# A change to a kernel

A Trainium2 kernel in Tile for eight cores. Each change is traced through the code before it is run; then its result is given, and at the end why.

## The inputs

From the reference program:

~~~python
kernel_name = 'mk_macaron_d1_jaxref_r8_24dc01'
~~~

The reference program's inputs, by name, type and shape, before any split over the cores:

~~~text
L0_attn_x: bfloat16 [4, 512, 128]
L0_attn_Wk: bfloat16 [128, 128]
L0_attn_Wq: bfloat16 [128, 128]
L0_attn_Wv: bfloat16 [128, 128]
L0_attn_Wa: bfloat16 [128, 128]
L0_attn_Wb: bfloat16 [128, 128]
L0_ffn_Wqkv: bfloat16 [6, 128, 3072]
L0_ffn_q_scale: bfloat16 [6, 64]
L0_ffn_k_scale: bfloat16 [6, 64]
L0_ffn_Wo: bfloat16 [6, 1024, 128]
L0_ffn_ln_g: bfloat16 [6, 128]
L0_ffn_ln_b: bfloat16 [6, 128]
L0_ffn_W1: bfloat16 [6, 128, 682]
L0_ffn_b1: bfloat16 [6, 682]
L0_ffn_W2: bfloat16 [6, 341, 128]
L0_ffn_b2: bfloat16 [6, 128]
~~~

## The kernel

This version passes the check below.

~~~python
import numpy as np
import ml_dtypes
import concourse.bass as bass
from concourse import mybir
BF = mybir.dt.bfloat16
F32 = mybir.dt.float32
AF = mybir.ActivationFunctionType
OP = mybir.AluOpType
AX = mybir.AxisListType
BFN = ml_dtypes.bfloat16
DEPTH = 6
NH = 34
MB = 162
EXP_SET = "natural_log_exp_and_others"
GELU_SET = "gelu_and_others"
GROUPS = [list(range(8))]
def input_shard_spec():
    return {"L0_attn_x": (("core_a", "core_b"), None, None)}
def _tables():
    half = np.arange(0, 64, 2, dtype=np.float64)
    inv_freq = 1.0 / 10000.0 ** (half / 64)
    base = (half + 0.4 * 64) / (1.4 * 64)
    def rot(pos, inv, mul):
        m = np.zeros((64, 64))
        th = pos * inv_freq
        sc = base ** (pos / 16.0)
        sc = (1.0 / sc if inv else sc) * mul
        i = np.arange(32)
        m[i, i] = np.cos(th) * sc
        m[i, i + 32] = -np.sin(th) * sc
        m[i + 32, i + 32] = np.cos(th) * sc
        m[i + 32, i] = np.sin(th) * sc
        out = np.zeros((128, 128))
        out[:64, :64] = m.T
        out[64:, 64:] = m.T
        return out
    rope = np.zeros((2, 128, 32, 128))
    for p in range(32):
        rope[0, :, p, :] = rot(p, False, 8.0)
        rope[1, :, p, :] = rot(p, True, 1.0)
    t = {"rope": rope.reshape(2, 128, 32 * 128).astype(BFN)}
    NEG = -1e30
    i = np.arange(32)[:, None]
    j = np.arange(32)[None, :]
    prev = np.where(j >= i, 0.0, NEG)
    own = np.where(j <= i, 0.0, NEG)
    ms = np.zeros((2, 128, 64))
    for par in range(2):
        for w in range(4):
            pv = np.full((32, 32), NEG) if (par == 0 and w == 0) else prev
            ms[par, w * 32:(w + 1) * 32, :32] = pv
            ms[par, w * 32:(w + 1) * 32, 32:] = own
    t["pt"] = ms.astype(BFN)
    t["flag"] = np.stack([np.zeros((128, 1)), np.ones((128, 1))]).astype(np.float32)
    sel = np.zeros((128, 8, 32))
    for b in range(8):
        for e in range(2):
            sel[e * 64:(e + 1) * 64, b, 2 * b + e] = 1.0
    selT = np.zeros((128, 2, 8, 128))
    for b in range(8):
        for e in range(2):
            selT[2 * b + e, 0, b, e * 64:(e + 1) * 64] = 1.0
            selT[32 + 2 * b + e, 1, b, e * 64:(e + 1) * 64] = 1.0
    oneh = np.zeros((128, 4, MB))
    for i in range(4):
        oneh[i, i, :] = 1.0
    cen = np.eye(128) - 1.0 / 128
    one = np.full((128, 128), 1.0 / 128)
    t["csta"] = np.concatenate([np.eye(128), cen, one, sel.reshape(128, 256), rot(-32, True, 1.0)], axis=1).astype(BFN)
    t["cstb"] = np.concatenate([selT.reshape(128, 2048), oneh.reshape(128, 4 * MB)], axis=1).astype(BFN)
    t["cstf"] = np.concatenate([np.eye(128), cen, one], axis=1).astype(np.float32)
    return t
def kernel(tc, ins, outs):
    nc = tc.nc
    out = outs[0]
    tb = {k: nc.inline_tensor(v, name="tbl_" + k) for k, v in _tables().items()}
    pid = nc.partition_id()
    par = pid % 2
    ACT, DVE, PE = mybir.EngineType.Activation, mybir.EngineType.DVE, mybir.EngineType.PE
    from contextlib import ExitStack
    with ExitStack() as es:
        cp = es.enter_context(tc.tile_pool(name="const", bufs=1))
        wk = es.enter_context(tc.tile_pool(name="work", bufs=2))
        st = es.enter_context(tc.tile_pool(name="state", bufs=2))
        ps = es.enter_context(tc.tile_pool(name="psb", bufs=3, space=bass.MemoryType.PSUM))
        pss = es.enter_context(tc.tile_pool(name="pss", bufs=2, space=bass.MemoryType.PSUM))
        def big():
            return ps.tile([128, 1024], F32, name="big")
        def sm():
            return pss.tile([128, 512], F32, name="sm")
        x_in = ins["L0_attn_x"]
        xr = x_in[0]
        xt = cp.tile([128, 2, 128], BF, name="xt")
        xh = cp.tile([NH, 128], BF, name="xh")
        csta = cp.tile([128, 128 * 4 + 256], BF, name="csta")
        cstb = cp.tile([128, 2048 + 4 * MB], BF, name="cstb")
        cstf = cp.tile([128, 384], F32, name="cstf")
        flag = cp.tile([128, 1], F32, name="flag")
        ptab0 = cp.tile([128, 64], BF, name="ptab0")
        ptab1 = cp.tile([128, 64], BF, name="ptab1")
        wp = es.enter_context(tc.tile_pool(name="wq", bufs=3))
        wq_tiles = []
        def load_wq(k):
            if k < 2 * DEPTH:
                t_ = wp.tile([128, 3072], BF, name="wqkv")
                nc.sync.dma_start(out=t_[:], in_=ins["L0_ffn_Wqkv"][k % DEPTH])
                wq_tiles.append(t_)
        rope = [cp.tile([128, 32, 128], BF, name=f"rope{i}") for i in range(2)]
        w1 = [cp.tile([128, 682], BF, name=f"w1_{l}") for l in range(DEPTH)]
        wo = [cp.tile([128, 8, 128], BF, name=f"wo{l}") for l in range(DEPTH)]
        w2 = [cp.tile([114, 3, 128], BF, name=f"w2_{l}") for l in range(DEPTH)]
        vrow = cp.tile([24, 128], BF, name="vrow")
        btab = cp.tile([128, DEPTH, 2, 128], BF, name="btab")
        b2t = cp.tile([128, DEPTH, 128], BF, name="b2t")
        nc.vector.memset(btab[:], 0.0)
        nc.vector.memset(b2t[:], 0.0)
        nc.sync.dma_start(out=xt[:], in_=xr[bass.ds(par * 256, 256), :].rearrange("(t p) d -> p t d", p=128))
        nc.sync.dma_start(out=xh[:], in_=xr[bass.ds(par * 222, NH), :])
        nc.sync.dma_start(out=csta[:], in_=tb["csta"][:])
        nc.scalar.dma_start(out=vrow[0:6, 0:64], in_=ins["L0_ffn_q_scale"][:, :])
        nc.scalar.dma_start(out=vrow[0:6, 64:128], in_=ins["L0_ffn_q_scale"][:, :])
        nc.scalar.dma_start(out=vrow[6:12, 0:64], in_=ins["L0_ffn_k_scale"][:, :])
        nc.scalar.dma_start(out=vrow[6:12, 64:128], in_=ins["L0_ffn_k_scale"][:, :])
        nc.scalar.dma_start(out=vrow[12:18, :], in_=ins["L0_ffn_ln_g"][:, :])
        nc.scalar.dma_start(out=vrow[18:24, :], in_=ins["L0_ffn_ln_b"][:, :])
        nc.sync.dma_start(out=cstf[:], in_=tb["cstf"][:])
        nc.sync.dma_start(out=flag[:], in_=tb["flag"][bass.ds(par, 1)].rearrange("o p c -> (o p) c"))
        load_wq(0)
        nc.sync.dma_start(out=cstb[:], in_=tb["cstb"][:])
        for i in (1, 0):
            nc.sync.dma_start(out=rope[i][:], in_=tb["rope"][i].rearrange("p (a b) -> p a b", b=128))
        nc.sync.dma_start(out=ptab0[:], in_=tb["pt"][bass.ds(par, 1)].rearrange("o p c -> (o p) c"))
        nc.sync.dma_start(out=ptab1[:], in_=tb["pt"][1])
        for i, r0 in enumerate((0, 114, 227)):
            nc.gpsimd.dma_start(out=btab[i:i + 1, :, :, 0:114], in_=ins["L0_ffn_b1"][:, :].rearrange("l (h f) -> l h f", h=2)[:, :, r0:r0 + 114].unsqueeze(0))
        nc.gpsimd.dma_start(out=b2t[3:4, :, :], in_=ins["L0_ffn_b2"][:, :].unsqueeze(0))
        load_wq(1)
        for l in range(DEPTH):
            nc.sync.dma_start(out=wo[l][:], in_=ins["L0_ffn_Wo"][l].rearrange("(b p) m -> p b m", p=128))
            nc.sync.dma_start(out=w1[l][:], in_=ins["L0_ffn_W1"][l])
            for i, r0 in enumerate((0, 114, 227)):
                nc.sync.dma_start(out=w2[l][:, i, :], in_=ins["L0_ffn_W2"][l][r0:r0 + 114, :])
        wat = {}
        for k in ("Wk", "Wq", "Wv", "Wa", "Wb"):
            wat[k] = cp.tile([128, 128], BF, name="at_" + k)
            nc.sync.dma_start(out=wat[k][:], in_=ins["L0_attn_" + k][:, :])
        ident = csta[:, 0:128]
        cen = csta[:, 128:256]
        onesd = csta[:, 256:384]
        shift = csta[:, 640:768]
        sel = csta[:, 384:640].rearrange("p (b m) -> p b m", b=8)
        selT = cstb[:, 0:2048].rearrange("p (k b m) -> p k b m", k=2, b=8)
        oneh = cstb[:, 2048:2048 + 4 * MB].rearrange("p (l m) -> p l m", l=4)
        identf = cstf[:, 0:128]
        cenf = cstf[:, 128:256]
        onesf = cstf[:, 256:384]
        epsn = cp.tile([128, 1], F32, name="epsn")
        nc.vector.memset(epsn[:], 1e-5)
        lnb8 = cp.tile([128, 1], F32, name="lnb8")
        nc.vector.memset(lnb8[:], float(8.0 * np.log(2.0)))
        rrt = [cp.tile([128, 160], BF, name=f"rr{t}") for t in range(2)]
        sqq1 = cp.tile([128, 8, 160], BF, name="sqq1")
        for t in range(2):
            nc.vector.memset(rrt[t][:], 0.0)
        nc.vector.memset(sqq1[:], 0.0)
        qsf = cp.tile([128, 2, DEPTH], F32, name="qsf")
        qinv = cp.tile([128, 2, DEPTH], F32, name="qinv")
        tmpq = cp.tile([128, 2, DEPTH], F32, name="tmpq")
        selq = cp.tile([128, 2, DEPTH, 8, 32], BF, name="selq")
        lng = cp.tile([128, 2, DEPTH], F32, name="lng")
        lnbz = cp.tile([128, DEPTH, 3, 32], BF, name="lnbz")
        nc.vector.memset(lnbz[:], 0.0)
        def prep_vec():
            vp = pss.tile([128, 1024], BF, name="smt", tag="sm")
            nc.tensor.transpose(vp[:, 0:24], vrow[:], ident[0:24, 0:24])
            nc.vector.tensor_copy(qsf[:].rearrange("p a l -> p (a l)"), vp[:, 0:12])
            nc.vector.tensor_copy(lng[:].rearrange("p a l -> p (a l)"), vp[:, 12:24])
            nc.vector.tensor_tensor(tmpq[:], qsf[:], qsf[:], OP.mult)
            nc.vector.tensor_scalar(tmpq[:], tmpq[:], float(2.0 ** -80), float(2.0 ** -39), OP.is_lt, OP.mult)
            nc.vector.tensor_tensor(qsf[:], qsf[:], tmpq[:], OP.add)
            nc.vector.tensor_tensor(tmpq[:], qsf[:], qsf[:], OP.mult)
            nc.vector.reciprocal(qinv[:], tmpq[:])
        def prep_lnb():
            for i in range(3):
                nc.vector.tensor_copy(lnbz[:, :, i, i], lng[:, 1, :])
        def prep_sel(l):
            for i in range(2):
                nc.vector.tensor_scalar(selq[:, i, l], sel, qinv[:, i, l:l + 1], None, OP.mult)
        def prep_ffn(l):
            bp = sm()
            for h in range(2):
                for i, r0 in enumerate((0, 114, 227)):
                    nc.tensor.matmul(bp[0:32, h * 128:h * 128 + 114], lnbz[:, l, i, :], w1[l][:, h * 341 + r0:h * 341 + r0 + 114], start=(i == 0), stop=(i == 2))
            bv = btab[0:3, l, :, 0:114]
            nc.vector.tensor_tensor(bv, bv, bp[0:3, 0:256].rearrange("p (h f) -> p h f", h=2)[:, :, 0:114], OP.add)
            nc.vector.tensor_scalar(w1[l][:], w1[l][:], lng[:, 0, l:l + 1], None, OP.mult)
            nc.vector.memset(w2[l][0:1, 2, :], 0.0)
        XF = cp.tile([128, 290], F32, name="XF")
        def load_x():
            tp = pss.tile([128, 1024], BF, name="smt", tag="sm")
            nc.tensor.transpose(tp[:, 0:NH], xh[:], ident[0:NH, 0:NH])
            nc.tensor.transpose(tp[:, NH:NH + 128], xt[:, 0, :], ident)
            nc.tensor.transpose(tp[:, NH + 128:NH + 256], xt[:, 1, :], ident)
            nc.vector.tensor_copy(XF[:], tp[:, 0:290])
        def rstd_of(var_ps, n, tag):
            pool = cp if tag == "m" else wk
            lv = pool.tile([128, n], F32, name="lv" + tag, tag="lv" + tag)
            nc.scalar.activation(lv[:], var_ps, AF.Ln, bias=epsn[:])
            rs = pool.tile([128, n], F32, name="rs" + tag, tag="rs" + tag)
            nc.scalar.activation(rs[:], lv[:], AF.Exp, scale=-0.5)
            return rs
        def ln_fm(dst, src, n, fill=None):
            xc = sm()
            vp = xc[:, 256:256 + n] if n <= 256 else sm()[:, 0:n]
            nc.tensor.matmul(xc[:, 0:n], cenf, src, start=True, stop=True)
            if fill:
                warm(*fill)
            sq = cp.tile([128, 290], F32, name="lnsq", tag="lnsq")
            nc.scalar.activation(sq[:, 0:n], xc[:, 0:n], AF.Square)
            nc.tensor.matmul(vp, onesf, sq[:, 0:n], start=True, stop=True)
            if fill:
                warm(*fill)
            lv = cp.tile([128, 290], F32, name="lvm", tag="lvm")
            nc.scalar.activation(lv[:, 0:n], vp, AF.Ln, bias=epsn[:])
            rs = cp.tile([128, 290], F32, name="rsm", tag="rsm")
            nc.scalar.activation(rs[:, 0:n], lv[:, 0:n], AF.Exp, scale=-0.5)
            nc.vector.tensor_tensor(dst, xc[:, 0:n], rs[:, 0:n], OP.mult)
        wf = {k: cp.tile([128, 128], F32, name="atf_" + k) for k in wat}
        t1 = cp.tile([128, 128], F32, name="t1")
        G = cp.tile([128, 128], F32, name="G")
        wbT = cp.tile([128, 128], F32, name="wbT")
        Hm = cp.tile([128, 128], BF, name="Hm")
        def prep_att(step):
            if step == 1:
                for k in wat:
                    nc.vector.tensor_copy(wf[k][:], wat[k][:])
                return
            p = sm()
            if step == 2:
                nc.tensor.matmul(p[:, 0:128], wf["Wa"][:], wf["Wq"][:], start=True, stop=True)
                nc.tensor.transpose(p[:, 128:256], wf["Wb"][:], identf)
                nc.vector.tensor_copy(t1[:], p[:, 0:128])
                nc.vector.tensor_copy(wbT[:], p[:, 128:256])
            elif step == 3:
                nc.tensor.matmul(p[:, 0:128], wf["Wk"][:], t1[:], start=True, stop=True)
                nc.tensor.matmul(p[:, 128:256], wf["Wv"][:], wbT[:], start=True, stop=True)
                nc.vector.tensor_copy(G[:], p[:, 0:128])
                nc.vector.tensor_copy(Hm[:], p[:, 128:256])
        def warm(dst, n):
            for _ in range(n):
                nc.tensor.matmul(dst, ident, cstb[:, 0:512], start=True, stop=True)
        class Tile_:
            def __init__(self, t, l, X, Xm, Xn, sh):
                self.hp, self.Ob = None, None
                self.t, self.l, self.X, self.Xm, self.Xn, self.sh = t, l, X, Xm, Xn, sh
                self.w = wq_tiles[sh["k"]]
                self.nk = 160 if t else 128
                self.k0 = 128 * t
                self.ko = 32 if t else 0
            def K(self):
                xs, rawk, w, l = self.sh["xs"], self.sh["rawk"], self.w, self.l
                pk = big()
                c0 = self.k0 + self.ko
                if self.t and self.l > 0:
                    warm(pk[:, 0:512], 1)
                for b in range(8):
                    nc.tensor.matmul(pk[:, b * 128:(b + 1) * 128], w[:, 1024 + b * 128:1024 + (b + 1) * 128], xs[:, c0:c0 + 128], start=True, stop=True)
                if self.t:
                    ph = sm()
                    for b in range(8):
                        nc.tensor.matmul(ph[:, b * 32:(b + 1) * 32], w[:, 1024 + b * 128:1024 + (b + 1) * 128], xs[:, 128:160], start=True, stop=True)
                nc.scalar.activation(rawk[:, :, c0:c0 + 128], pk[:].rearrange("p (b c) -> p b c", b=8), AF.Identity, scale=qsf[:, 1, l:l + 1])
                if self.t:
                    nc.vector.tensor_scalar(rawk[:, :, 128:160], ph[:, 0:256].rearrange("p (b c) -> p b c", b=8), qsf[:, 1, l:l + 1], None, OP.mult)
            def SK(self):
                rawk, sqk, l, nk = self.sh["rawk"], self.sh["sqk"], self.l, self.nk
                a, e = self.k0, self.k0 + nk
                nc.vector.tensor_tensor(sqk[:, :, a:e], rawk[:, :, a:e], rawk[:, :, a:e], OP.mult)
            def NK(self):
                rawk, sqk, l, nk = self.sh["rawk"], self.sh["sqk"], self.l, self.nk
                a, e = self.k0, self.k0 + nk
                self.n2 = sm()
                for b in range(8):
                    nc.tensor.matmul(self.n2[32:64, 0:nk], selq[:, 1, l, b, :], sqk[:, b, a:e], start=(b == 0), stop=(b == 7))
            def Q(self):
                xs, w, l = self.sh["xs"], self.w, self.l
                m0 = 32 + 128 * self.t
                p = big()
                for b in range(8):
                    nc.tensor.matmul(p[:, b * 128:(b + 1) * 128], w[:, b * 128:(b + 1) * 128], xs[:, m0:m0 + 128], start=True, stop=True)
                self.rawq = wk.tile([128, 8, 128], BF, name="rawq")
                nc.scalar.activation(self.rawq[:].rearrange("p b c -> p (b c)"), p[:], AF.Identity, scale=qsf[:, 0, l:l + 1])
            def SQ(self):
                l, nk, rawq = self.l, self.nk, self.rawq
                if self.t:
                    sqq = sqq1
                    nc.vector.tensor_tensor(sqq1[:, :, 32:160], rawq[:], rawq[:], OP.mult)
                else:
                    sqq = wk.tile([128, 8, 128], BF, name="sqq0", bufs=1)
                    nc.vector.tensor_tensor(sqq[:], rawq[:], rawq[:], OP.mult)
                self.sqq = sqq
            def NQ(self):
                l, nk, sqq = self.l, self.nk, self.sqq
                for b in range(8):
                    nc.tensor.matmul(self.n2[0:32, 0:nk], selq[:, 0, l, b, :], sqq[:, b, :], start=(b == 0), stop=(b == 7))
                self.nf = wk.tile([64, 160], F32, name="nf")
                nc.vector.tensor_scalar(self.nf[:, 0:nk], self.n2[0:64, 0:nk], 1e-24, None, OP.max)
            def NR(self):
                nk = self.nk
                lnn = wk.tile([64, 160], F32, name="lnn")
                nc.scalar.activation(lnn[:, 0:nk], self.nf[:, 0:nk], AF.Ln, scale=65536.0)
                nc.scalar.activation(rrt[self.t][0:64, 0:nk], lnn[:, 0:nk], AF.Exp, bias=lnb8[0:64], scale=-0.5)
            def VM(self, hh):
                if hh == 0:
                    self.v2 = wk.tile([128, 4, 512], BF, name="v2")
                    self.vp = {}
                xs, w = self.sh["xs"], self.w
                p = self.vp[hh] = big()
                for wl in (2 * hh, 2 * hh + 1):
                    g = 4 * self.t + wl
                    for e in range(2):
                        wv = w[:, 2048:3072].rearrange("p (b f) -> p b f", f=128)[:, :, e * 64:(e + 1) * 64]
                        nc.tensor.matmul(p[e * 64:(e + 1) * 64, (wl % 2) * 512:(wl % 2) * 512 + 512], xs[:, g * 32:g * 32 + 64], wv, start=True, stop=True)
            def VE(self, hh):
                nc.scalar.activation(self.v2[:, 2 * hh:2 * hh + 2, :], self.vp[hh][:].rearrange("p (a b) -> p a b", a=2), AF.Copy)
            def PF(self):
                if self.sh["k"] < DEPTH:
                    if self.l == 0:
                        prep_lnb()
                    prep_ffn(self.l)
                    if 1 <= self.l <= 3:
                        prep_att(self.l)
            def OW(self, n):
                if self.Ob is None:
                    self.Ob = big()
                warm(self.Ob[:, 0:512], n)
            def GA(self):
                self.hp = big()
            def GX(self, n):
                warm(self.hp[:, 0:512], n)
            def HK(self):
                rawk, rr = self.sh["rawk"], rrt[self.t]
                c0 = self.k0 + self.ko
                if self.t:
                    ph = sm()
                    for b in range(8):
                        nc.tensor.matmul(ph[:, b * 32:(b + 1) * 32], selT[:, 1, b, :], rr[:, 0:32], start=True, stop=True)
                    rh = rawk[:, :, 128:160]
                    nc.vector.tensor_tensor(rh, rh, ph[:, 0:256].rearrange("p (b c) -> p b c", b=8), OP.mult)
                p = big()
                for b in range(8):
                    nc.tensor.matmul(p[:, b * 128:(b + 1) * 128], selT[:, 1, b, :], rr[:, self.ko:self.ko + 128], start=True, stop=True)
                rk = rawk[:, :, c0:c0 + 128]
                nc.vector.tensor_tensor(rk, rk, p[:].rearrange("p (b c) -> p b c", b=8), OP.mult)
            def HQ(self):
                p = big()
                for b in range(8):
                    nc.tensor.matmul(p[:, b * 128:(b + 1) * 128], selT[:, 0, b, :], rrt[self.t][:, self.ko:self.ko + 128], start=True, stop=True)
                rq = self.rawq[:].rearrange("p b c -> p (b c)")
                nc.vector.tensor_tensor(rq, rq, p[:], OP.mult)
            def RO(self):
                KK, rw = self.sh["KK"], self.sh["rawk"][:].rearrange("p b (w i) -> p b w i", i=32)
                p = big()
                rv = rw.rearrange("p b w i -> p w b i")
                if self.t:
                    ph = sm()
                    for i in range(32):
                        dst = p[:, (i // 12) * 512 + (i % 12) * 40:(i // 12) * 512 + (i % 12) * 40 + 40] if i < 24 else ph[:, (i - 24) * 40:(i - 23) * 40]
                        nc.tensor.matmul(dst, rope[1][:, i, :], rv[:, 4:9, :, i], start=True, stop=True)
                    kv = KK[:, 1, 4:9].rearrange("p w b i -> p (w b) i")
                    nc.scalar.activation(kv[:, :, 0:24].rearrange("p c (h i) -> p c h i", h=2),
                                         p[:].rearrange("p (h x) -> p h x", h=2)[:, :, 0:480].rearrange("p h (i c) -> p c h i", c=40), AF.Copy)
                    nc.scalar.activation(kv[:, :, 24:32], ph[:, 0:320].rearrange("p (i c) -> p c i", c=40), AF.Copy)
                else:
                    warm(p[:, 0:512], 1)
                    for i in range(32):
                        nc.tensor.matmul(p[:, i * 32:(i + 1) * 32], rope[1][:, i, :], rv[:, 0:4, :, i], start=True, stop=True)
                    nc.scalar.activation(KK[:, 1, 0:4].rearrange("p w b i -> p (w b) i"), p[:].rearrange("p (i c) -> p c i", i=32), AF.Copy)
            def RP(self):
                KK, g0 = self.sh["KK"], 4 * self.t
                p = big()
                src = KK[:, 1, g0:g0 + 4].rearrange("p w b i -> p (w b i)")
                for h in range(2):
                    nc.tensor.matmul(p[:, h * 512:(h + 1) * 512], shift, src[:, h * 512:(h + 1) * 512], start=True, stop=True)
                nc.scalar.activation(KK[:, 0, g0 + 1:g0 + 5].rearrange("p w b i -> p (w b i)"), p[:], AF.Copy)
            def RQ(self):
                self.qq = wk.tile([128, 8, 4, 32], BF, name="qq")
                p = big()
                qw = self.rawq[:].rearrange("p b (w i) -> p b w i", i=32)
                for i in range(32):
                    nc.tensor.matmul(p[:, i * 32:(i + 1) * 32], rope[0][:, i, :], qw[:, :, :, i], start=True, stop=True)
                nc.scalar.activation(self.qq[:].rearrange("p b w i -> p (b w) i"), p[:].rearrange("p (i c) -> p c i", i=32), AF.Copy)
            def scores(self, last):
                mS = ptab1 if self.t else ptab0
                S = big()
                for e in range(2):
                    nc.tensor.matmul(S[:, e * 512:(e + 1) * 512].rearrange("p (b j) -> p b j", j=64), ident, mS[:].unsqueeze(1).to_broadcast([128, 8, 64]), start=True, stop=False)
                for b in range(8):
                    for wl in range(4):
                        for e in range(2):
                            r0 = e * 64
                            oc = e * 512 + b * 64
                            nc.tensor.matmul(S[wl * 32:wl * 32 + 32, oc:oc + 64].rearrange("p (a j) -> p a j", a=2), self.qq[r0:r0 + 64, b, wl, :], self.sh["KK"][r0:r0 + 64, :, 4 * self.t + wl + 1, b, :], start=False, stop=(last and b == 7))
                return S
            def S1(self):
                S = self.scores(True)
                self.nmax = wk.tile([128, 16], BF, name="nmax")
                nc.vector.tensor_reduce(self.nmax[:], S[:].rearrange("p (h j) -> p h j", j=64), AX.X, OP.max, negate=True)
            def S2(self):
                self.S = self.scores(False)
            def EX(self):
                S = self.S
                for e in range(2):
                    nc.tensor.matmul(S[:, e * 512:(e + 1) * 512].rearrange("p (b j) -> p b j", j=64), ident, self.nmax[:, e * 8:(e + 1) * 8].unsqueeze(2).to_broadcast([128, 8, 64]), start=False, stop=True)
                self.P = wk.tile([128, 2, 64, 8], BF, name="P")
                nc.scalar.activation(self.P[:].rearrange("p e j b -> p e b j"), S[:].rearrange("p (e b j) -> p e b j", e=2, j=64), AF.Exp)
            def SM(self):
                P = self.P
                den = wk.tile([128, 16], F32, name="den")
                rden = wk.tile([128, 16], BF, name="rden")
                nc.vector.tensor_reduce(den[:].rearrange("p (e b) -> p e b", e=2), P[:].rearrange("p e j b -> p e b j"), AX.X, OP.add)
                with nc.allow_low_precision("softmax row factor"):
                    nc.vector.reciprocal(rden[:], den[:])
                nc.vector.tensor_tensor(P[:], P[:], rden[:].rearrange("p (e b) -> p e b", e=2).unsqueeze(2).to_broadcast([128, 2, 64, 8]), OP.mult)
            def TR(self):
                pb = pss.tile([128, 8, 128], BF, name="smt", tag="sm")
                for b in range(8):
                    nc.tensor.transpose(pb[:, b, :], self.P[:].rearrange("p e j b -> p b (e j)")[:, b], ident)
                self.PT = wk.tile([128, 8, 128], BF, name="PT")
                nc.vector.tensor_copy(self.PT[:], pb[:])
            def O(self):
                O = self.Ob if self.Ob is not None else big()
                Ov = O[:].rearrange("p (b c) -> p b c", b=8)
                for wl in range(4):
                    for b in range(8):
                        for e in range(2):
                            r0 = e * 64
                            nc.tensor.matmul(Ov[r0:r0 + 64, b, wl * 32:wl * 32 + 32], self.v2[r0:r0 + 64, wl, b * 64:(b + 1) * 64], self.PT[r0:r0 + 64, b, wl * 32:wl * 32 + 32], start=True, stop=True)
                self.Os = wk.tile([128, 8, 128], BF, name="Os")
                nc.scalar.activation(self.Os[:], Ov, AF.Copy)
            def W(self):
                wop = sm()
                for b in range(8):
                    nc.tensor.matmul(wop[:, 0:128], wo[self.l][:, b, :], self.Os[:, b, :], start=(b == 0), stop=(b == 7))
                X, Xm, a0 = self.X, self.Xm, NH + 128 * self.t
                if self.t == 0:
                    xs2 = self.xs2
                    nc.vector.tensor_tensor(xs2[0:64, 33:161], X[0:64, a0:a0 + 128], wop[0:64, 0:128], OP.add)
                    nc.vector.tensor_tensor(xs2[64:128, 34:162], X[64:128, a0:a0 + 128], wop[64:128, 0:128], OP.add)
                self.wop = wop
                if self.t == 1:
                    self.WX()
            def WX(self):
                a0 = NH + 128 * self.t
                nc.vector.tensor_tensor(self.Xm[:, a0:a0 + 128], self.X[:, a0:a0 + 128], self.wop[:, 0:128], OP.add)
            def XC(self):
                every = st.tile([128, 8, NH], F32, name="every")
                with tc.collective(replica_groups=GROUPS, shared_outs=[every[:]], sems=1) as cc:
                    (recv,) = cc.sems
                    inc = cc.remote_dma_broadcast_einops(every[:], self.Xm[:, 256:290], remote_sem=recv, repeat="R p f -> S p R f")
                    cc.wait_inc(recv, inc, acquire=[every[:]])
                self.sh["every"] = every
            def LC(self):
                t, Xm = self.t, self.Xm
                T, m = (129, 127) if t else (-33, MB)
                xs2 = self.xs2 = wk.tile([128, m], BF, name=f"xs2{t}", bufs=1)
                if t:
                    nc.vector.tensor_copy(xs2[0:64, :], Xm[0:64, T + NH:T + NH + m])
                    nc.scalar.activation(xs2[64:128, :], Xm[64:128, T + NH - 1:T + NH - 1 + m], AF.Copy)
                else:
                    nc.vector.tensor_scalar(Xm[:, 0:NH], self.sh["every"][:, bass.ds((pid // 2) * 2, 1), :].rearrange("p o f -> p (o f)"), flag[:], None, OP.mult)
                    nc.vector.tensor_copy(xs2[0:64, 0:33], Xm[0:64, 1:NH])
                    nc.vector.tensor_copy(xs2[64:128, 0:NH], Xm[64:128, 0:NH])
                    nc.vector.tensor_copy(xs2[0:64, 161:162], Xm[0:64, 162:163])
            def LM(self):
                t, xs2 = self.t, self.xs2
                m = 127 if t else MB
                xc = sm()
                nc.tensor.matmul(xc[:, 0:m], cen, xs2[:], start=True, stop=True)
                lsq = wk.tile([128, m], BF, name=f"lsq{t}", bufs=1)
                nc.scalar.activation(lsq[:], xc[:, 0:m], AF.Square)
                self.lsq, self.xc = lsq, xc
            def LV(self):
                t, lsq = self.t, self.lsq
                m = 127 if t else MB
                vp = self.xc[:, 256:256 + m]
                nc.tensor.matmul(vp, onesd, lsq[:], start=True, stop=True)
                self.rs = rstd_of(vp, m, f"t{t}")
            def LB(self):
                t, rs, xc = self.t, self.rs, self.xc
                m = 127 if t else MB
                self.xn = wk.tile([128, m], BF, name=f"xn{t}", bufs=1)
                nc.vector.tensor_tensor(self.xn[:], xc[:, 0:m], rs[:], OP.mult)
            def GB(self):
                t, l = self.t, self.l
                m = 127 if t else MB
                hp = self.hp = self.hp if self.hp is not None else big()
                for half in (1, 0):
                    nc.tensor.matmul(hp[0:114, half * 512:half * 512 + 3 * m].rearrange("p (i m) -> p i m", i=3), btab[:, l, half, 0:114], oneh[:, 0:3, 0:m], start=True, stop=False)
            def GW(self):
                t, l, hp = self.t, self.l, self.hp
                m = 127 if t else MB
                for half in (1, 0):
                    for i in range(3):
                        f0 = (0, 114, 227)[i] + 341 * half
                        nc.tensor.matmul(hp[0:114, half * 512 + i * m: half * 512 + (i + 1) * m], w1[l][:, f0:f0 + 114], self.xn[:], start=False, stop=(i == 2))
            def GV(self):
                m = 127 if self.t else MB
                self.va = wk.tile([114, 3 * m], BF, name=f"va{self.t}", bufs=1)
                nc.vector.tensor_copy(self.va[:], self.hp[0:114, 0:3 * m])
            def GG(self):
                t, l, hp = self.t, self.l, self.hp
                m = 127 if t else MB
                gl = wk.tile([114, 3 * m], BF, name=f"gl{t}", bufs=1)
                nc.scalar.activation(gl[:], hp[0:114, 512:512 + 3 * m], AF.Gelu)
                self.hh = wk.tile([114, 3, m], BF, name=f"hh{t}", bufs=1)
                nc.vector.tensor_tensor(self.hh[:].rearrange("p a b -> p (a b)"), self.va[:] if t else hp[0:114, 0:3 * m], gl[:], OP.mult)
            def Y(self, nwarm):
                t, l = self.t, self.l
                m = 127 if t else MB
                self.yp = yp = sm()
                warm(yp[:], nwarm)
                nc.tensor.matmul(yp[:, 0:m], b2t[:, l, :], oneh[:, 3, 0:m], start=True, stop=False)
                for i in range(3):
                    nc.tensor.matmul(yp[:, 0:m], w2[l][:, i, :], self.hh[:, i, :], start=False, stop=(i == 2))
            def YX(self, xs):
                Xm, yp = self.Xm, self.yp
                if self.t:
                    nc.vector.tensor_tensor(xs[0:64, 161:288], Xm[0:64, 163:290], yp[0:64, 0:127], OP.add)
                    nc.vector.tensor_tensor(xs[64:128, 162:288], Xm[64:128, 163:289], yp[64:128, 0:126], OP.add)
                else:
                    nc.vector.tensor_tensor(xs[0:64, 128:161], Xm[0:64, 130:163], yp[0:64, 129:162], OP.add)
                    nc.vector.tensor_tensor(xs[64:128, 128:162], Xm[64:128, 129:163], yp[64:128, 128:162], OP.add)
            def YA(self):
                Xm, Xn, yp = self.Xm, self.Xn, self.yp
                if self.t == 0:
                    nc.vector.tensor_tensor(Xn[:, NH:NH + 129], Xm[:, NH:NH + 129], yp[:, 33:162], OP.add)
                else:
                    nc.vector.tensor_tensor(Xn[:, 163:290], Xm[:, 163:290], yp[:, 0:127], OP.add)
            def YH(self):
                nc.vector.scalar_tensor_tensor(self.Xn[:, 1:NH], self.yp[:, 0:33], flag[:], self.Xm[:, 1:NH], OP.mult, OP.add)
        def warm_sm(n):
            p = sm()
            warm(p[:], n)
        ORDER = ("K1 Q1 SK1 K0 SQ1 SK0 Q0 NK1 NQ1 VM01 VM11 NR1 VE01 VE11 NK0 SQ0 HK1 NQ0 HQ1 NR0 RO1 HK0 RQ1 RP1 HQ0 "
                 "S11 RO0 S21 EX1 PF0 RQ0 RP0 SM1 VM00 VE00 S10 S20 TR1 EX0 VM10 VE10 O1 OW30 SM0 W1 OW10 XC1 LC1 TR0 LM1 OW10 LV1 LB1 O0 "
                 "GB1 GW1 GV1 LC0 W0").split()
        def vsplit(s_):
            name, t = s_[:-1], int(s_[-1])
            if name[-1].isdigit() and name[0] in "VOG":
                return name[:-1], t, (int(name[-1]),)
            return name, t, ()
        def run_pass(X, base):
            def mk_xs(X):
                xs = st.tile([128, 288], BF, name="xs")
                nc.vector.tensor_copy(xs[0:64, 128:288], X[0:64, 130:290])
                nc.scalar.activation(xs[64:128, 128:288], X[64:128, 129:289], AF.Copy)
                return xs
            def mk_xs2(xs, X):
                nc.vector.tensor_copy(xs[0:64, 0:128], X[0:64, 2:130])
                nc.vector.tensor_copy(xs[64:128, 0:128], X[64:128, 1:129])
            xs = mk_xs(X)
            mk_xs2(xs, X)
            for l in range(DEPTH):
                load_wq(base + l + 2)
                Xm = st.tile([128, 290], F32, name="Xm")
                Xn = st.tile([128, 290], F32, name="Xn")
                sh = {"k": base + l, "xs": xs, "KK": st.tile([128, 2, 9, 8, 32], BF, name="KK", bufs=1), "rawk": st.tile([128, 8, 288], BF, name="rawk"), "sqk": st.tile([128, 8, 288], BF, name="sqk", bufs=1)}
                if base == 0 and l == 0:
                    prep_sel(l)
                T = [Tile_(t, l, X, Xm, Xn, sh) for t in range(2)]
                for n_, s_ in enumerate(ORDER):
                    nm_, t_, ar_ = vsplit(s_)
                    getattr(T[t_], nm_)(*ar_)
                    if n_ == 0:
                        if base == 0 and l > 0:
                            prep_sel(l)
                T[0].LM()
                T[0].WX()
                T[0].GB()
                T[0].LV()
                nc.scalar.preload_act_table_set(GELU_SET)
                T[0].LB()
                warm_sm(2)
                T[0].GW()
                T[1].GG()
                T[0].GG()
                nc.scalar.preload_act_table_set(EXP_SET)
                T[1].Y(3)
                T[0].Y(0)
                X = Xn
                if l < DEPTH - 1:
                    xs = st.tile([128, 288], BF, name="xs")
                    T[1].YX(xs)
                    T[0].YX(xs)
                T[1].YA()
                T[0].YA()
                T[0].YH()
                if l < DEPTH - 1:
                    mk_xs2(xs, X)
            return X
        nc.scalar.preload_act_table_set(EXP_SET)
        with tc.manual_schedule(engines={ACT, DVE, PE}):
            X0 = cp.tile([128, 290], F32, name="X0")
            load_x()
            prep_vec()
            ln_fm(X0[:], XF[:], 290)
            nc.vector.tensor_scalar(X0[:, 0:NH], X0[:, 0:NH], flag[:], None, OP.mult)
            Y = run_pass(X0, 0)
            XX = cp.tile([128, 512], F32, name="XX")
            X1 = XX[:, 0:256]
            nc.vector.scalar_tensor_tensor(X1, Y[:, NH:290], 0.5, XF[:, NH:290], OP.mult, OP.add)
            XA = cp.tile([128, 8, 256], F32, name="XA", tag="ga")
            with tc.collective(replica_groups=GROUPS, shared_outs=[XA[:]], sems=1) as cc:
                (recv,) = cc.sems
                inc = cc.remote_dma_broadcast_einops(XA[:], X1, remote_sem=recv, repeat="R p f -> S p R f")
                cc.wait_inc(recv, inc, acquire=[XA[:]])
            LF = cp.tile([128, 512], F32, name="LF")
            LB = cp.tile([128, 512], BF, name="LB")
            Z = cp.tile([128, 512], F32, name="Z")
            U = cp.tile([128, 4, 128], BF, name="U")
            E, W_ = big(), big()
            warm(W_[:, 0:512], 2)
            QT = ((128, 128, NH + 128), (0, 128, NH), (478, NH, 0))
            for i in range(2):
                cs = slice(256 * i, 256 * i + 256)
                if i == 1:
                    nc.vector.tensor_copy(XX[:, cs], XA[:, bass.ds((pid // 2) * 2 + (1 - par), 1), :].rearrange("p o f -> p (o f)"))
                ln_fm(LF[:, cs], XX[:, cs], 256, (W_[:, 0:512], 2 + i))
                warm(W_[:, 0:512], 2 * i)
                zp = sm()
                nc.tensor.matmul(zp[:, 0:256], G[:], LF[:, cs], start=True, stop=True)
                nc.scalar.activation(LB[:, cs], LF[:, cs], AF.Copy)
                up = sm()
                for kt in range(2):
                    nc.tensor.matmul(up[:, kt * 128:(kt + 1) * 128], LB[:, (2 * i + kt) * 128:(2 * i + kt + 1) * 128], Hm[:], start=True, stop=True)
                nc.vector.tensor_copy(Z[:, cs], zp[:, 0:256])
                nc.scalar.activation(U[:, 2 * i:2 * i + 2, :], up[:, 0:256].rearrange("p (a b) -> p a b", a=2), AF.Copy)
                for j, (c0, nq, xo) in enumerate(QT[0:2 + i]):
                    if j < 2:
                        nc.tensor.matmul(E[:, j * 512 + 256 * i:j * 512 + 256 * i + 256], LF[:, c0:c0 + nq], Z[:, cs], start=True, stop=True)
                    else:
                        nc.tensor.matmul(W_[0:nq, 512:1024], LF[:, c0:c0 + nq], Z[:], start=True, stop=True)
                if i == 0:
                    warm(W_[:, 0:512], 2)
            X2 = cp.tile([128, 290], F32, name="X2")
            X3 = cp.tile([128, 290], F32, name="X3")
            es, mxs, Pms, sms, rcs, Pns, tps, Pts = [], [], [], [], [], [], [], []
            for j, (c0, nq, xo) in enumerate(QT):
                es.append((E[:, 0:512], E[:, 512:1024], W_[:, 512:1024])[j])
            for j, (c0, nq, xo) in enumerate(QT):
                mx = cp.tile([128, 1], F32, name=f"mx{j}")
                nc.vector.tensor_reduce(mx[0:nq], es[j][0:nq, :], AX.X, OP.max, negate=True)
                Pm = cp.tile([128, 512], BF, name=f"Pm{j}")
                sm_ = cp.tile([128, 1], F32, name=f"sm_{j}")
                nc.scalar.activation(Pm[0:nq, :], es[j][0:nq, :], AF.Exp, bias=mx[0:nq], accum_out=sm_[0:nq])
                Pms.append(Pm)
                sms.append(sm_)
            def m_norm(j):
                nq = QT[j][1]
                rc = cp.tile([128, 1], F32, name=f"rc{j}")
                nc.vector.reciprocal(rc[0:nq], sms[j][0:nq])
                Pn = cp.tile([128, 512], BF, name=f"Pn{j}")
                nc.vector.tensor_scalar(Pn[0:nq, :], Pms[j][0:nq, :], rc[0:nq], None, OP.mult)
                Pns.append(Pn)
            def m_tr(j):
                nq = QT[j][1]
                tpp = pss.tile([128, 1024], BF, name="smt", tag="sm")
                for kt in range(4):
                    nc.tensor.transpose(tpp[:, kt * nq:(kt + 1) * nq], Pns[j][0:nq, kt * 128:(kt + 1) * 128], ident[0:nq, 0:nq])
                Pt = cp.tile([128, 4, 128], BF, name=f"Pt{j}")
                src = tpp[:, 0:4 * nq].rearrange("p (a b) -> p a b", a=4)
                if j == 1:
                    nc.scalar.activation(Pt[:, :, 0:nq], src, AF.Copy)
                else:
                    nc.vector.tensor_copy(Pt[:, :, 0:nq], src)
                Pts.append(Pt)
            def m_av(j):
                c0, nq, xo = QT[j]
                av = sm()
                for kt in range(4):
                    nc.tensor.matmul(av[:, 0:nq], U[:, kt, :], Pts[j][:, kt, 0:nq], start=(kt == 0), stop=(kt == 3))
                nc.vector.tensor_tensor(X2[:, xo:xo + nq], XX[:, c0:c0 + nq], av[:, 0:nq], OP.add)
            m_norm(0)
            m_tr(0)
            m_norm(1)
            m_tr(1)
            m_norm(2)
            m_av(0)
            m_tr(2)
            m_av(1)
            m_av(2)
            ln_fm(X3[:], X2[:], 290, (E[:, 0:512], 2))
            nc.vector.tensor_scalar(X3[:, 0:NH], X3[:, 0:NH], flag[:], None, OP.mult)
            Y2 = run_pass(X3, DEPTH)
            X4 = cp.tile([128, 256], F32, name="X4")
            nc.vector.scalar_tensor_tensor(X4[:], Y2[:, NH:290], 0.5, X2[:, NH:290], OP.mult, OP.add)
            p = sm()
            x4v = X4[:].rearrange("d (p t) -> d t p", t=2)
            nc.tensor.transpose(p[:, 0:128], x4v[:, 0, :], identf)
            nc.tensor.transpose(p[:, 128:256], x4v[:, 1, :], identf)
            mine = cp.tile([128, 256], BF, name="mine")
            nc.vector.tensor_copy(mine[:], p[:, 0:256])
            allo = cp.tile([128, 8, 256], BF, name="allo", tag="ga")
            with tc.collective(replica_groups=GROUPS, shared_outs=[allo[:]], sems=1) as cc:
                (recv,) = cc.sems
                inc = cc.remote_dma_broadcast_einops(allo[:], mine[:], remote_sem=recv, repeat="R p f -> S p R f")
                cc.wait_inc(recv, inc, acquire=[allo[:]])
            for r in range(4):
                ov = out[r].rearrange("(c p t) d -> p c t d", c=2, t=2)
                nc.sync.dma_start(out=ov, in_=allo[:, 2 * r:2 * r + 2, :].rearrange("p c (t d) -> p c t d", t=2))
~~~

## The check

Each version is built for the chip and then run in the instruction-level simulator with its race detector on. The run must end, and the outputs must be finite and agree with the reference within bounds. A version can fail by a data race, a semaphore race, a deadlock, NaN or inf, wrong values, a read of memory that it has not written, or a refusal by the build. The simulator fills memory that was never written with NaN and refuses most reads of bytes that still belong to an earlier tile. Tile gives a tile its slot at its first write; tiles of one tag take their slots in the order in which the code first writes them, while other ready work may be reordered; a deadlock over slots is found when the kernel is built. The race detector takes semaphore waits and drains, with what follows from them, as order. Queue order serves between TensorE's matmuls and transposes, except in the row-tile case below; on another engine it does not order a compute instruction's write after an earlier compute instruction's read, whatever the distance. It also counts as data races, when nothing orders them, two engines on one PSUM bank and 32-partition quadrant, reads included; two matmuls from different row tiles of one tiling mode into one bank and quadrant; and two Pool instructions in which different Q7 cores both read or both write the same 16 partitions, the cores being counted from each operand's start partition. A wait on an engine's compute instruction covers its earlier compute instructions. Most reads of SBUF or PSUM bytes last written under another tensor's name are refused, padding included.

## Change 1, to the kernel above

~~~diff
--- before.py
+++ after.py
@@ -338,44 +338,57 @@
                 self.hp = big()
             def GX(self, n):
                 warm(self.hp[:, 0:512], n)
-            def HK(self):
-                rawk, rr = self.sh["rawk"], rrt[self.t]
-                c0 = self.k0 + self.ko
-                if self.t:
+            def RK(self):
+                rr, t = rrt[self.t], self.t
+                self.rks = wk.tile([128, 5, 8, 32], BF, name="rks")
+                if t:
                     ph = sm()
                     for b in range(8):
                         nc.tensor.matmul(ph[:, b * 32:(b + 1) * 32], selT[:, 1, b, :], rr[:, 0:32], start=True, stop=True)
-                    rh = rawk[:, :, 128:160]
-                    nc.vector.tensor_tensor(rh, rh, ph[:, 0:256].rearrange("p (b c) -> p b c", b=8), OP.mult)
                 p = big()
                 for b in range(8):
                     nc.tensor.matmul(p[:, b * 128:(b + 1) * 128], selT[:, 1, b, :], rr[:, self.ko:self.ko + 128], start=True, stop=True)
-                rk = rawk[:, :, c0:c0 + 128]
-                nc.vector.tensor_tensor(rk, rk, p[:].rearrange("p (b c) -> p b c", b=8), OP.mult)
-            def HQ(self):
+                if t:
+                    nc.scalar.activation(self.rks[:, 0].rearrange("p b i -> p (b i)"), ph[:, 0:256], AF.Copy)
+                nc.scalar.activation(self.rks[:, t:t + 4].rearrange("p w b i -> p b w i"), p[:].rearrange("p (b w i) -> p b w i", b=8, w=4), AF.Copy)
+            def QR(self):
                 p = big()
                 for b in range(8):
                     nc.tensor.matmul(p[:, b * 128:(b + 1) * 128], selT[:, 0, b, :], rrt[self.t][:, self.ko:self.ko + 128], start=True, stop=True)
-                rq = self.rawq[:].rearrange("p b c -> p (b c)")
-                nc.vector.tensor_tensor(rq, rq, p[:], OP.mult)
+                self.rqs = wk.tile([128, 1024], BF, name="rqs")
+                nc.scalar.activation(self.rqs[:], p[:], AF.Copy)
             def RO(self):
-                KK, rw = self.sh["KK"], self.sh["rawk"][:].rearrange("p b (w i) -> p b w i", i=32)
-                p = big()
-                rv = rw.rearrange("p b w i -> p w b i")
+                rv = self.sh["rawk"][:].rearrange("p b (w i) -> p w b i", i=32)
+                p = self.rop = big()
                 if self.t:
-                    ph = sm()
+                    ph = self.roh = sm()
                     for i in range(32):
                         dst = p[:, (i // 12) * 512 + (i % 12) * 40:(i // 12) * 512 + (i % 12) * 40 + 40] if i < 24 else ph[:, (i - 24) * 40:(i - 23) * 40]
                         nc.tensor.matmul(dst, rope[1][:, i, :], rv[:, 4:9, :, i], start=True, stop=True)
-                    kv = KK[:, 1, 4:9].rearrange("p w b i -> p (w b) i")
-                    nc.scalar.activation(kv[:, :, 0:24].rearrange("p c (h i) -> p c h i", h=2),
-                                         p[:].rearrange("p (h x) -> p h x", h=2)[:, :, 0:480].rearrange("p h (i c) -> p c h i", c=40), AF.Copy)
-                    nc.scalar.activation(kv[:, :, 24:32], ph[:, 0:320].rearrange("p (i c) -> p c i", c=40), AF.Copy)
                 else:
-                    warm(p[:, 0:512], 1)
                     for i in range(32):
                         nc.tensor.matmul(p[:, i * 32:(i + 1) * 32], rope[1][:, i, :], rv[:, 0:4, :, i], start=True, stop=True)
-                    nc.scalar.activation(KK[:, 1, 0:4].rearrange("p w b i -> p (w b) i"), p[:].rearrange("p (i c) -> p c i", i=32), AF.Copy)
+            def OE(self):
+                KK, p = self.sh["KK"], self.rop
+                if self.t:
+                    kv = KK[:, 1, 4:9].rearrange("p w b i -> p (w b) i")
+                    rv = self.rks[:].rearrange("p w b i -> p (w b) i")
+                    nc.vector.tensor_tensor(kv[:, :, 0:24].rearrange("p c (h i) -> p c h i", h=2),
+                                            p[:].rearrange("p (h x) -> p h x", h=2)[:, :, 0:480].rearrange("p h (i c) -> p c h i", c=40),
+                                            rv[:, :, 0:24].rearrange("p c (h i) -> p c h i", h=2), OP.mult)
+                    nc.vector.tensor_tensor(kv[:, :, 24:32], self.roh[:, 0:320].rearrange("p (i c) -> p c i", c=40), rv[:, :, 24:32], OP.mult)
+                else:
+                    nc.vector.tensor_tensor(KK[:, 1, 0:4].rearrange("p w b i -> p (w b) i"), p[:].rearrange("p (i c) -> p c i", i=32),
+                                            self.rks[:, 0:4].rearrange("p w b i -> p (w b) i"), OP.mult)
+            def RQ(self):
+                p = self.rqp = big()
+                qw = self.rawq[:].rearrange("p b (w i) -> p b w i", i=32)
+                for i in range(32):
+                    nc.tensor.matmul(p[:, i * 32:(i + 1) * 32], rope[0][:, i, :], qw[:, :, :, i], start=True, stop=True)
+            def QE(self):
+                self.qq = wk.tile([128, 8, 4, 32], BF, name="qq")
+                nc.vector.tensor_tensor(self.qq[:].rearrange("p b w i -> p (b w) i"), self.rqp[:].rearrange("p (i c) -> p c i", i=32),
+                                        self.rqs[:].rearrange("p (c i) -> p c i", i=32), OP.mult)
             def RP(self):
                 KK, g0 = self.sh["KK"], 4 * self.t
                 p = big()
@@ -383,13 +396,6 @@
                 for h in range(2):
                     nc.tensor.matmul(p[:, h * 512:(h + 1) * 512], shift, src[:, h * 512:(h + 1) * 512], start=True, stop=True)
                 nc.scalar.activation(KK[:, 0, g0 + 1:g0 + 5].rearrange("p w b i -> p (w b i)"), p[:], AF.Copy)
-            def RQ(self):
-                self.qq = wk.tile([128, 8, 4, 32], BF, name="qq")
-                p = big()
-                qw = self.rawq[:].rearrange("p b (w i) -> p b w i", i=32)
-                for i in range(32):
-                    nc.tensor.matmul(p[:, i * 32:(i + 1) * 32], rope[0][:, i, :], qw[:, :, :, i], start=True, stop=True)
-                nc.scalar.activation(self.qq[:].rearrange("p b w i -> p (b w) i"), p[:].rearrange("p (i c) -> p c i", i=32), AF.Copy)
             def scores(self, last):
                 mS = ptab1 if self.t else ptab0
                 S = big()
@@ -542,8 +548,8 @@
         def warm_sm(n):
             p = sm()
             warm(p[:], n)
-        ORDER = ("K1 Q1 SK1 K0 SQ1 SK0 Q0 NK1 NQ1 VM01 VM11 NR1 VE01 VE11 NK0 SQ0 HK1 NQ0 HQ1 NR0 RO1 HK0 RQ1 RP1 HQ0 "
-                 "S11 RO0 S21 EX1 PF0 RQ0 RP0 SM1 VM00 VE00 S10 S20 TR1 EX0 VM10 VE10 O1 OW30 SM0 W1 OW10 XC1 LC1 TR0 LM1 OW10 LV1 LB1 O0 "
+        ORDER = ("K1 Q1 SK1 K0 SQ1 SK0 Q0 NK1 NQ1 RO1 VM01 NR1 VE01 NK0 SQ0 RK1 NQ0 RQ1 NR0 QR1 OE1 RP1 QE1 RK0 RO0 "
+                 "S11 QR0 OE0 S21 RQ0 EX1 PF0 QE0 RP0 SM1 VM11 VE11 VM00 VE00 S10 S20 TR1 EX0 VM10 VE10 O1 OW30 SM0 W1 OW10 XC1 LC1 TR0 LM1 OW10 LV1 LB1 O0 "
                  "GB1 GW1 GV1 LC0 W0").split()
         def vsplit(s_):
             name, t = s_[:-1], int(s_[-1])
~~~

### Trace

1. The diff, hunk by hunk.
 - HK is replaced by RK: new tile `rks` [128,5,8,32] BF (pool `wk`, 2 bufs). PSUM `ph = sm()` (t=1 only) and `p = big()` are copied by ScalarE into `rks`.
 - HQ is replaced by QR: `p = big()` is copied by ScalarE into a new `rqs` [128,1024] BF.
 - RO now only runs the rope matmuls, into `self.rop = big()` and, for t=1, `self.roh = sm()`. The evacuation is gone and so is one warm matmul.
 - OE is new: VectorE multiplies `rop`/`roh` by `rks` into KK.
 - RQ keeps its PSUM as `self.rqp`; QE is new and multiplies `rqp` by `rqs` into `qq`.
 - The old RQ is deleted. ORDER moves RO1 before the norm step of tile 0, moves VM11/VE11 later, and places RK, QR, OE and QE.

2. Values. Old: K is scaled by the per-position, per-head factor, then rotated. New: rotate, then scale. A rope matrix mixes the 64 rows of one head at one position, and the selT factor is constant over those rows, so the factor commutes with the rotation. Is the index layout equal? For t=1, `rv[:, 4:9]` gives columns ordered (w b), 5*8 = 40 per position. `rks[:]` as "p w b i -> p (w b) i" has 40 rows as well; `rks[:,0]` comes from `rr[:, 0:32]` (halo) and `rks[:,1:5]` from `rr[:, 32:160]`. For t=0, ko = 0 and `rks[:,0:4]` is written and read; window 4 is neither. The q side has c = (b w) in both `rqp` and `rqs`. The layouts match.

3. Operand rules. OE and QE each have one PSUM input and one SBUF input on VectorE; the Trainium skill page on PSUM allows at most one PSUM tensor input. Outputs are in SBUF. ScalarE reads PSUM and writes SBUF in RK and QR. This closes.

4. First read of the new tiles. `rks` slots 0..4 for t=1 are written by the two activations of RK1 before OE1; `rqs` in full by QR1 before QE1; RK0 and QR0 likewise come before OE0 and QE0. RO1 needs all of `rawk` 128:288, which K1 writes in full. KK[:,1,4:9] is written by OE1, and RP1, after it, reads windows 4..7. This closes.

5. `big` slots, three of two banks each. After RO1, `rop` is held until OE1. VM01 takes a second, released by VE01, which precedes RK1 on ScalarE. RK1's `p` takes the third, released by its copy. RQ1's `rqp` takes VM01's slot, QR1's `p` takes RK1's, and OE1 then frees `rop`. RP1, RK0 and RO0 follow; at S11 and QR0 only `rop0` stays long. S21 and RQ0 hold two. No more than three are live at once in this stretch. This closes.

6. `sm` slots. The pool is `pss` with bufs=2, and `sm()` has the default tag "sm", shared with "smt". The question: how many `sm` tiles are live around RK1, now that `roh` outlives RO1? PE order comes from the trace order, since ACT, DVE and PE lie inside `tc.manual_schedule(engines={ACT, DVE, PE})`. The order is "... NK1 NQ1 RO1 VM01 NR1 VE01 NK0 SQ0 RK1 NQ0 RQ1 NR0 QR1 OE1".
 - K1's `ph` is released by the VectorE tensor_scalar in K1.
 - NK1: `self.n2 = sm()` for tile 1, slot A. Its last reader is the `nf` max in NQ1, on VectorE.
 - RO1: `self.roh = sm()`, first written at i = 24, in slot B. Its only reader is the second `tensor_tensor` in OE1.
 - NK0: `self.n2 = sm()` for tile 0. Slot A is free after NQ1's `nf`, so tile 0's n2 takes A. It is held until NQ0, whose PE matmuls write `n2[0:32]` and whose VectorE max reads `n2[0:64]`.
 - RK1: `ph = sm()` and its first matmul `nc.tensor.matmul(ph[:, b * 32:...], selT[:, 1, b, :], rr[:, 0:32])`. A third live `sm` tile is wanted with two slots.

7. Can either slot free before that matmul?
 - Slot A (n2 of tile 0): needs NQ0's eight matmuls and the max. On the PE queue NQ0 comes after RK1, so the matmuls stand behind the blocked one. Not free.
 - Slot B (`roh`): needs OE1 on VectorE. OE1 reads `self.roh[:, 0:320]` together with `rv[:, :, 24:32]`, which is `rks`. `rks[:, 0]` comes from `nc.scalar.activation(self.rks[:, 0]..., ph[:, 0:256], AF.Copy)`, which reads this very `ph`. Not free.
 So RK1's `ph` waits for a slot whose release depends on RK1 itself, or on PE work queued behind it. Both routes are circular.

8. Is there an escape? In the passing order the same spot held HK1's `ph` and n2 of tile 0: NK0, HK1, NQ0, two live tiles for two slots, because RO1 came after and evacuated `roh` inside its own step. The change stretches `roh` across NK0 and RK1. Tile releases a tile only after all its accessors, and OE1 is an accessor of `roh`. Letting NQ0 run ahead of RK1 would free slot A, but PE follows the written order here. The situation arises in the very first layer, l = 0, and is independent of timing.

9. Other places, briefly. VM11 later: `self.vp` and `v2` are made in VM01, and VE11 precedes O1. The slot count: S21's S is freed by EX1, leaving space for VM11 and VM00. SBUF growth is 2*2560 + 2*2048 = 9216 bytes per partition; the full total is not formed here, because the tile list is long. `rrt[1]` is read by RK1 and QR1 before the next layer's NR1 rewrites it, an order Tile tracks.

10. Weighing. Layout, operand rules and the `big` slots hold. The `sm` tag needs three live tiles (`roh`, n2 of tile 0, RK1's `ph`) against `bufs=2`, with circular release on the first layer and on every schedule that keeps the written PE order. The forecast is a slot deadlock, found when the kernel is built. The unsummed SBUF growth is the only rival and is far less certain.

Verdict before the run: it deadlocks (chance of passing: 4 in 100).

### Result

The version deadlocked.

~~~text
concourse.bass_interp.DeadlockException: Deadlock detected!
Tile sm_417 (needed by I-418, InstMatmult from kernel.py::347) is waiting for a slot of tag 'sm' (without tag= or offset=, a tile's tag is its name) of pool 'pss' (bufs=2); all of that tag's slots are held by sm_362, sm_405.
Tile wqkv_1194 (needed by I-1195, InstDMACopy from kernel.py::106) is waiting for a slot of tag 'wqkv' (without tag= or offset=, a tile's tag is its name) of pool 'wq' (bufs=3); all of that tag's slots are held by wqkv_163, wqkv_174, wqkv_278.
If the tiles on a line above must be live at the same time, raise bufs= for their tag or give some of them another tag.
Core 0, ins I-419, InstMatmult from kernel.py::347 deadlocked waiting for instruction I-418, InstMatmult from kernel.py::347 to start in instruction I-419
Core 0, ins I-420, InstMatmult from kernel.py::347 deadlocked waiting for instruction I-418, InstMatmult from kernel.py::347 to start in instruction I-420
Core 0, ins I-422, InstMatmult from kernel.py::347 deadlocked waiting for instruction I-419, InstMatmult from kernels/tile_own_2
~~~

## Trying a fix

Steps 6 and 7 found it: `sm_417` is RK1's `ph`, wanted by I-418 at line 347; the holders `sm_362` and `sm_405` are `roh` and tile 0's `n2`. The `wqkv_1194` line follows from the stall. NQ0 before RK1 frees `n2` without shortening `roh`.

~~~diff
--- before.py
+++ after.py
@@ -549,5 +549,5 @@
             p = sm()
             warm(p[:], n)
-        ORDER = ("K1 Q1 SK1 K0 SQ1 SK0 Q0 NK1 NQ1 RO1 VM01 NR1 VE01 NK0 SQ0 RK1 NQ0 RQ1 NR0 QR1 OE1 RP1 QE1 RK0 RO0 "
+        ORDER = ("K1 Q1 SK1 K0 SQ1 SK0 Q0 NK1 NQ1 RO1 VM01 NR1 VE01 NK0 SQ0 NQ0 RK1 RQ1 NR0 QR1 OE1 RP1 QE1 RK0 RO0 "
                  "S11 QR0 OE0 S21 RQ0 EX1 PF0 QE0 RP0 SM1 VM11 VE11 VM00 VE00 S10 S20 TR1 EX0 VM10 VE10 O1 OW30 SM0 W1 OW10 XC1 LC1 TR0 LM1 OW10 LV1 LB1 O0 "
                  "GB1 GW1 GV1 LC0 W0").split()
~~~

NQ0 needs only `n2`, `selq` and SQ0's squares, all earlier. Its max frees `n2`, so `roh` and `ph` are the only `sm` tiles at RK1. The `big` count peaks at three, at QR1. The remaining risk is SBUF: with `rks` and `rqs` the tiles sum to about 212,200 bytes per partition against roughly 208 KiB, 212,992 bytes, so any unseen reservation could overflow it. Chance of passing: 85 in 100.

The patched version passed the check.

The pass confirms that finishing `n2` before RK1 removes the slot deadlock, and that no second fault stood behind it in the check; the patched version was not run on a chip. It cures the fault and keeps every new step of the change. Given up is RK1 as PE work between SQ0 and NQ0. RK0 and RO0 take no `sm` tile, so that side needs no mending. The pass shows that SBUF fits. The forecast's sum was somewhat high: a recount of the printed tiles, each rounded up to 32 bytes, gives about 211,200 bytes per partition.

## Why change 1 failed

With ACT, DVE and PE inside `tc.manual_schedule`, each follows the written order, and a slot frees only after all accessors of its tile. That is Tile's release rule; the message itself shows only holders and a waiter. So a third `sm` tile deadlocks when the release of both holders depends on that tile or on work queued behind it. Before the change RO1 came after NQ0 and evacuated its own halo, which left `n2` and `ph` at HK1.

On a chip. The build stops while the instructions are being ordered, so no program exists and nothing reaches a chip.

The trace in hindsight. The forecast was right, by the right cause. Steps 6 and 7 decided it. The recount agrees: `roh` begins at i = 24, `rks` and `rqs` add 5120 + 4096 = 9216 bytes, and three `big` slots suffice. Step 9 left the SBUF total unsummed; the patched version keeps the same tiles and passes, so that doubt is settled, as are the layout of step 2 and the `big` count of step 5.

To carry over. When a change splits a step so that its PSUM tile is evacuated later, list every tile of that tag that is live or first written in between, and check whether any release depends on work behind the tile that waits.
